# A change to a kernel

A Trainium2 kernel in raw Bass. Each change is traced through the code before it is run; then its result is given, and at the end why.

## The inputs

The reference program's inputs, by name, type and shape:

~~~text
x: float32 [4, 512, 256]
ctx_1024: float32 [4, 512, 256]
L0_xattn_Wq: float32 [256, 256]
L0_xattn_bq: float32 [256]
L0_xattn_Wk: float32 [256, 256]
L0_xattn_bk: float32 [256]
L0_xattn_Wv: float32 [256, 256]
L0_xattn_bv: float32 [256]
L0_xattn_Wo: float32 [256, 256]
L0_xattn_bo: float32 [256]
L0_ffn_norm_w: float32 [256]
L0_ffn_wq: float32 [256, 2048]
L0_ffn_keys: float32 [8, 64, 2, 128]
L0_ffn_expert_down: float32 [4096, 256]
L0_ffn_expert_up: float32 [4096, 256]
~~~

## The kernel

This version passes the check below. Parts that the changes do not touch are left out, as marked.

~~~python
import numpy as np
import concourse.bass as bass
from concourse import mybir
from contextlib import ExitStack
F32 = mybir.dt.float32
BF16 = mybir.dt.bfloat16
I32 = mybir.dt.int32
U32 = mybir.dt.uint32
ALU = mybir.AluOpType
ACT = mybir.ActivationFunctionType
AX = mybir.AxisListType
B, S, D = 4, 512, 256
NT = B * S
P = 128
KD = D // P
H, DK = 16, 16
HG = 4
NG = B * H // HG
TB = S // P
# ... lines 20 to 23 left out
MR = 2
EPS = 1e-5
FH, NK, TOPK = 8, 64, 16
NE = NK * NK
HP = FH * 2
JL = NE // P
TILES = NT // P
CH = 2
TC = CH * P
TK = 16
BPT = P // TK
PAIR = 2
# ... lines 36 to 39 left out
for _a, _n in enumerate(ROWS):
# ... lines 41 to 48 left out
        self.tensor, self.words, self.at = tensor, words, 0
    def take(self, words, dt=F32):
        a = self.at
        self.at += (words + 7) // 8 * 8
        assert self.at <= self.words, self.at
        v = self.tensor[:, a:a + words]
        return v if dt == F32 else v.bitcast(dt)
def build(nc, x, ctx_in, Wq, bq, Wk, bk, Wv, bv, Wo, bo, norm_w, wq, keys, down, up, out):
    ctx = ExitStack()
    with ctx:
        def sem(name):
            return ctx.enter_context(nc.semaphore(name))
# ... lines 61 to 67 left out
        mem = Arena(ctx.enter_context(nc.sbuf_tensor("mem", [P, WORDS], F32)), WORDS)
        psum = [ctx.enter_context(nc.psum_tensor(f"bank{i}", [P, 512], F32)) for i in range(8)]
# ... lines 70 to 88 left out
        wpos = mem.take(P)
        wres = mem.take(P)
        tok = mem.take(5 * P // 2, BF16).rearrange("p (c n) -> p c n", c=5)
# ... lines 92 to 98 stand in the diff
        cT = mem.take(KD * S).rearrange("p (k t) -> p k t", k=KD)
        proj = [mem.take(S) for _ in range(2)]
        rest = mem.take(S)
        part = [mem.take(3 * S // 2, BF16).rearrange("p (c t) -> p c t", c=3) for _ in range(2)]
        qst = [mem.take(HG * S // 2, BF16).rearrange("p (h t) -> p h t", h=HG) for _ in range(4)]
# ... lines 104 to 109 stand in the diff
        x1 = [mem.take(CH * D).rearrange("p (t d) -> p t d", t=CH) for _ in range(2)]
        y_sb = [mem.take(CH * D).rearrange("p (t d) -> p t d", t=CH) for _ in range(2)]
        rest_own = y_sb[0].rearrange("p t d -> p (t d)")
        xnT = [mem.take(KD * TC).rearrange("p (k t) -> p k t", k=KD) for _ in range(2)]
        w_sb = [mem.take(KD * D).rearrange("p (k n) -> p k n", k=KD) for _ in range(4)]
        Wq_sb, Wk_sb, Wv_sb, Wo_sb = w_sb
        bqk = mem.take(2 * KD).rearrange("p (w k) -> p w k", w=2)
        nw = mem.take(KD)
# ... lines 118 to 127 stand in the diff
        rstd = [mem.take(TB) for _ in range(2)]
        half = mem.take(TB)
        half_exp = mem.take(1)
# ... lines 131 to 145 stand in the diff
        oj = [mem.take(JL * TK // 2, BF16).rearrange("p (a c t) -> p a c t", a=TP, c=JL) for _ in range(2)]
# ... lines 147 to 157 stand in the diff
            n = n_tiles * len(TASKS)
            return [(first + t * (steps - first) // n, t // len(TASKS), *TASKS[t % len(TASKS)]) for t in range(n)]
# ... lines 160 to 166 stand in the diff
                  (0, "proj", (0, 1)), (0, "proj", (0, 2)), (0, "proj", (0, 3)), (0, "v", (0, 0)), (0, "v", (0, 1))]
        plan = []
        for g in range(SLOTS):
            b, r = g // HG, g % HG
# ... lines 171 to 185 left out
            if g % 2 == 0 and g >= choice_start(0):
# ... lines 187 to 189 left out
                if 1 <= tile <= NA:
                    ev.append((6, "tok", tile - 1))
            if g < JL // 2:
                ev.append((7, "down", g))
# ... lines 194 to 200 stand in the diff
            e = order[(name, index)]
            return e % 2, e // 2, psum[6 + e % 2]
        def wait_taken(eng, name, index):
            bank, n, _ = place(name, index)
            eng.wait_ge(misc_read[bank], n + 1)
        def wait_filled(eng, name, index):
            bank, n, ps = place(name, index)
            eng.wait_ge(misc_full[bank], n + 1)
            return ps, misc_read[bank]
# ... lines 210 to 230 left out
        pv_done = sem("pv_done")
        o_ev = sem("o_ev")
        nrm = sem("nrm")
        x_bo = sem("x_bo")
        e_stat = sem("e_stat")
        e_scale = sem("e_scale")
        e_fin = sem("e_fin")
        e_out = sem("e_out")
        x1_wr = [sem(f"x1_wr{i}") for i in range(2)]
        xn_wr = [sem(f"xn_wr{i}") for i in range(2)]
# ... lines 241 to 247 stand in the diff
        econst = sem("econst")
        iconst = sem("iconst")
        pcd = sem("pcd")
# ... lines 251 to 266 left out
        tok_wr = sem("tok_wr")
# ... lines 268 to 284 left out
        def parts_ready(eng, b, n):
            if b == 0 and n % 2:
                eng.wait_ge(split_own, 4 * (n // 2 + 1))
            else:
                eng.wait_ge(split, 4 * (pool_splits(b, n) + 1))
        def sim_filled(eng, tile):
            if isinstance(tile, int) and tile < NA:
                if tile >= 0:
                    wait_filled(eng, "sim", (tile, 1))
            else:
                eng.wait_ge(sim_mm, tile * 2 - (2 * NA - 2))
        def sim_taken(eng, tile):
            if isinstance(tile, int) and tile < NA:
                wait_taken(eng, "sim", (tile, 0))
                wait_taken(eng, "sim", (tile, 1))
            else:
                eng.wait_ge(sim_ev, tile * 2 - (2 * NA - 2))
        def tok_filled(eng, tile):
            if isinstance(tile, int) and tile < NA:
                if tile >= 0:
# ... lines 305 to 311 stand in the diff
            elif isinstance(c, int) and c < 16:
                if c >= 0:
                    eng.wait_ge(ow_rdy, c + 1 - sum(o < c for o in OWN))
            else:
                eng.wait_ge(ow_rdy, c + (1 - len(OWN)))
        def product_made(eng, k, q):
            if q % 2:
                eng.wait_ge(m_pool, k * 8 + (q // 2 + 1))
            else:
                eng.wait_ge(m_rdy, k * 8 + (q // 2 + 1))
        def at_least(eng, s, value):
            if isinstance(value, int) and value <= 0:
                return
            eng.wait_ge(s, value)
        class Steps:
# ... lines 327 to 332 left out
            def after(self, n):
                self.eng.wait_ge(self.s, n)
# ... lines 335 to 337 left out
            def restart(self):
                if self.n:
                    self.after(self.n)
                    self.eng.sem_clear(self.s)
# ... lines 342 to 361 stand in the diff
                par = (0 if kk0 is None else kk0) + sl
                now = {"tasks": [(t0 + t, kind, i) for s, t, kind, i in tasks if s == x],
                       "fetch": [t0 + (t + 1) for s, t, kind, i in tasks if s == x and (kind, i) == ("search", 4)],
                       "mult": [(t0 + (t + 1), x - s) for s, t, kind, i in tasks
                                if x - s in (0, 1) and (kind, i) == ("choose", 3)],
                       "sums": [(t0 + t, 2 * i // FH) for s, t, kind, i in tasks if s + 1 == x and kind == "search" and
# ... lines 368 to 374 stand in the diff
                now["turned"] = turned
                yield x % 16, k0 + sl, par % 2, kk, now
        def back(k, par, kk, q, lag):
# ... lines 378 to 387 left out
        def _(sp):
            def load_weight(n, src, done):
                sp.dma_start(w_sb[n], src.rearrange("(k p) n -> p k n", p=P)).then_inc(done, 16)
            def load_x(b):
                if b >= 3:
                    wait_taken(sp, "o", (b - 3, 1))
                sp.dma_start(x_sb[b % 3], x[b].rearrange("(t p) d -> p t d", p=P)).then_inc(x_ld[b % 3], 16)
# ... lines 395 to 401 left out
            def load_stacks(g):
# ... lines 403 to 405 left out
                if g >= 4:
                    sp.wait_ge(pv_done, 4 * (g - 3))
# ... lines 408 to 428 left out
            def store_half(b, e):
                n = 2 * b + e
                rows = slice(b * S + e * TC, b * S + (e + 1) * TC)
                sp.wait_ge(e_out, 2 * (n + 1))
                sp.dma_start(x1_d[rows, :].rearrange("(t p) d -> p t d", p=P), x1[e]).then_inc(x1_wr[e], 16)
                wait_taken(sp, "yT", (b, e))
                sp.dma_start(xn_d[:, :, rows], xnT[e]).then_inc(xn_wr[e], 16)
                if n == HBN - 1:
                    sp.dma_start(xn_d[:, :, NT:NT + P], xnT[e][:, :, TC - P:TC]).then_inc(xn_wr[e], 16)
            def load_sim_input(tile):
                if not isinstance(tile, int) or tile > 0:
                    sim_filled(sp, tile - 1)
                sp.dma_start(xs, xn_d[:, :, bass.ds(tile * P, P)]).then_inc(xs_ld, 16)
            def store_choice(tile):
                if isinstance(tile, int) and tile < NA:
                    wait_taken(sp, "tok", tile)
                else:
                    sp.wait_ge(tok_ev, tile - (NA - 1))
                sp.dma_start(tok_d[bass.ds(tile * P, P), :], tokS.rearrange("p b c t -> p (b c t)")).then_inc(tok_wr, 16)
# ... lines 448 to 458 left out
            sp.dma_start(bo_sb, bo.rearrange("(o n) -> o n", o=1).to_broadcast([P, D])).then_inc(o_ld, 16)
# ... lines 460 to 467 left out
            for g in range(SLOTS):
# ... lines 469 to 482 left out
                if g < JL // 2:
                    wait_taken(sp, "down", g)
                    sp.dma_start(downT_d[:, :, 2 * g:2 * g + 2, :], dT[g % 2]).then_inc(dT_wr[g % 2], 16)
                tile = (g + 1 - choice_start(0)) // 2
                if g == choice_start(tile) - 1 and 0 <= tile < NA:
                    for e in range(2):
                        sp.wait_ge(xn_wr[e], 16 * (tile // TB + 1))
# ... lines 490 to 503 stand in the diff
                    block_weighed(sp, (tile - 3) * BPT - 2)
# ... lines 505 to 521 stand in the diff
                          .then_inc(xr_ld, 16)
                    if q == 2 and on(kk, -1, 6):
                        at_least(sp, g_mm, k * 16)
                        sp.dma_start(xm[1 - par], xn_d[:, :, bass.ds((k + 1) * TC, TC)]).then_inc(xm_ld[1 - par], 16)
# ... lines 526 to 540 left out
        def _(pool):
# ... lines 542 to 544 left out
            nc.gpsimd.memset(place_of[:, 0:1], NK << LOW).then_inc(econst, 1)
# ... lines 546 to 548 left out
            nc.gpsimd.iota(pcode, pattern=[[0, FH], [1, NC]], base=8, channel_multiplier=0).then_inc(econst, 1)
# ... lines 550 to 583 left out
            def weight_parts(v):
                w, c = wpos, tok
                pool.wait_ge(dec_w, v + 1)
                tok_filled(pool, v - 1)
                steps.all()
                n = steps.count(nc.gpsimd.tensor_tensor(w, wf, one.to_broadcast([P, P]), ALU.mult))
                steps.after(n)
                n = steps.count(nc.gpsimd.tensor_scalar(w, w, 0.0, None, ALU.max))
                steps.after(n)
                n = steps.count(nc.gpsimd.tensor_copy(c[:, 2, :], w))
                steps.after(n)
                n = steps.count(nc.gpsimd.tensor_tensor(wres, w, c[:, 2, :], ALU.subtract))
                steps.after(n)
                n = steps.count(nc.gpsimd.tensor_copy(c[:, 3, :], wres))
                steps.after(n)
                nc.gpsimd.tensor_tensor(c[:, 4, :], wres, c[:, 3, :], ALU.subtract).then_inc(wsp, 1)
# ... lines 600 to 617 left out
            def second_scale(n):
                a, r, v1, v2, v3, s2 = chain
                base = 6 * n
                pool.wait_ge(e_stat, 4 * (n + 1))
                if n:
                    pool.wait_ge(e_out, 2 * n)
                nc.gpsimd.tensor_scalar(a, mve[:, :, 1], EPS, None, ALU.add).then_inc(e_scale, 1)
                pool.wait_ge(e_scale, base + 1)
                nc.gpsimd.tensor_tensor(r, a, half[:, 0:CH], ALU.pow).then_inc(e_scale, 1)
                pool.wait_ge(e_scale, base + 2)
                nc.gpsimd.tensor_tensor(v1, mve[:, :, 1], r, ALU.mult).then_inc(e_scale, 1)
                pool.wait_ge(e_scale, base + 3)
                nc.gpsimd.tensor_tensor(v2, v1, r, ALU.mult).then_inc(e_scale, 1)
                pool.wait_ge(e_scale, base + 4)
                nc.gpsimd.tensor_scalar(v3, v2, EPS, None, ALU.add).then_inc(e_scale, 1)
                pool.wait_ge(e_scale, base + 5)
                nc.gpsimd.tensor_tensor(v2, v3, half[:, 0:CH], ALU.pow).then_inc(e_scale, 1)
                pool.wait_ge(e_scale, base + 6)
                nc.gpsimd.tensor_tensor(s2, v2, r, ALU.mult).then_inc(e_fin, 1)
# ... lines 637 to 644 left out
            for i in range(4):
                pool.wait_ge(consts, 5 + i)
                nc.gpsimd.memset(kst[i][SK:SK + MR], 1.0).then_inc(consts, 1)
# ... lines 648 to 652 left out
            numbers = p_sb[2].rearrange("p h t -> p (h t)")[:, 0:P * PAIR].bitcast(I32).rearrange("p (c t) -> p c t", c=P)
            nc.gpsimd.iota(numbers, pattern=[[1, P], [0, PAIR]], base=0, channel_multiplier=0).then_inc(iconst, 1)
            pool.wait_ge(iconst, 1)
            nc.gpsimd.tensor_copy(iota, numbers).then_inc(iconst, 1)
            for g in range(SLOTS):
# ... lines 658 to 660 left out
                ends = g == choice_start(tile) + 1 and 0 <= tile < NA
# ... lines 662 to 671 left out
                        split_projection(b + 1, n)
                if r == 2 and b >= 1:
                    second_scale(2 * (b - 1))
# ... lines 675 to 685 stand in the diff
                i0, i1 = weighing(q, tokT[2 * (1 - par) + q // BPT])
                nc.gpsimd.tensor_tensor(ow[q % 2], i0, i1, ALU.mult).then_inc(ow_rdy, 1)
            def weigh_hidden(k, par, q):
# ... lines 689 to 691 left out
                nc.gpsimd.tensor_tensor(gm[q % 4], gm[q % 4], coef[par][:, 2 * q:2 * q + 2, :], ALU.mult)\
                  .then_inc(m_pool, 1)
            def run(*where):
# ... lines 695 to 700 stand in the diff
                    for tile, half in now["sums"]:
                        candidates(tile, half)
                    for tile in now["numbers"]:
                        expert_numbers(tile)
                    for tile, kind, i in now["tasks"]:
# ... lines 706 to 712 stand in the diff
            act.wait_ge(consts, 2)
            nc.scalar.activation(half_exp, ones[:, 0:1], ACT.Exp).then_inc(table, 1)
            def take(name, index):
# ... lines 716 to 718 left out
                if name in ("xT", "cT"):
# ... lines 720 to 722 left out
                    nc.scalar.copy(dst[:, :, e * TC:(e + 1) * TC], src).then_inc(done, 1)
# ... lines 724 to 731 left out
                elif name == "v":
                    b, e = index
                    if b >= 2:
                        act.wait_ge(pv_done, 16 * (b - 1))
# ... lines 736 to 741 left out
                elif name == "max":
                    if index >= 2:
                        act.wait_ge(mr_wr[index % 2], 16 * (index // 2))
                    nc.scalar.copy(mrow[index % 2][0:MR * HG, :], ps[0:MR * HG, 0:S // 2].bitcast(BF16)).then_inc(done, 1)
# ... lines 746 to 753 left out
                elif name == "yT":
# ... lines 755 to 757 left out
                    if b >= 1:
                        act.wait_ge(xn_wr[e], 16 * b)
# ... lines 760 to 763 left out
                elif name == "down":
                    src = ps[:, :].rearrange("p (k j e) -> p k j e", k=KD, j=2)
                    if index >= 2:
                        act.wait_ge(dT_wr[index % 2], 16 * (index // 2))
                    nc.scalar.copy(dT[index % 2], src).then_inc(done, 1)
                elif name == "sim":
                    tile, n = index
                    if tile and n == 0:
                        act.wait_ge(st1, FH * tile)
                    nc.scalar.copy(sim[:, n * 512:(n + 1) * 512], ps[:, :]).then_inc(done, 1)
                elif name == "tok":
                    if index:
                        act.wait_ge(tok_wr, 16 * index)
                    nc.scalar.copy(tokS, ps[:, 0:5 * P // 2].bitcast(BF16).rearrange("p (c b t) -> p b c t", c=5, b=BPT))\
                      .then_inc(done, 1)
                elif name == "wqT":
                    if index >= 1:
                        wait_taken(act, "wqk", index - 1)
                    nc.scalar.copy(wqT, ps[:, :].rearrange("p (c k f) -> p c k f", c=2, k=KD)).then_inc(done, 1)
                elif name == "kyT":
                    nc.scalar.copy(kyT, ps[:, 0:2 * NK].rearrange("p (c n) -> p c n", c=2)).then_inc(done, 1)
                elif name == "wqk":
                    src = ps[:, 0:KD * 2 * NK].rearrange("p (k n) -> p k n", k=KD)
                    nc.scalar.copy(wqk[:, :, index * 2 * NK:(index + 1) * 2 * NK], src).then_inc(done, 1)
                else:
                    raise ValueError(name)
            def probabilities(g, i):
# ... lines 791 to 793 left out
                if quad >= 3 and hh == 0:
                    act.wait_ge(pv_done, quad - 2)
                if quad == 2 and hh == 0:
# ... lines 797 to 819 stand in the diff
                    at_least(act, st1, tile * FH)
                nc.scalar.copy(sim[:, n * 512:(n + 1) * 512], psum[0][:, :]).then_inc(sim_ev, 1)
            def take_tok(tile):
                tok_filled(act, tile)
                act.wait_ge(tok_wr, tile * 16)
                nc.scalar.copy(tokS, psum[1][:, 0:5 * P // 2].bitcast(BF16).rearrange("p (c b t) -> p b c t", c=5, b=BPT))\
# ... lines 826 to 832 stand in the diff
                else:
                    nc.scalar.activation(bank, bank, ACT.Gelu).then_inc(g_act, 1)
            def take_coef(k, par, q):
# ... lines 836 to 839 left out
                src = psum[2 + q % 2][:, :].rearrange("p (t j) -> p j t", j=JL)
                nc.scalar.copy(coef[1 - par][:, :, q * TK:(q + 1) * TK], src).then_inc(c_ev, 1)
# ... lines 842 to 849 stand in the diff
                        gelu(k * 16 + q, q)
# ... lines 851 to 856 stand in the diff
                        take_tok(tile)
                    for tile, n in now["mult"]:
                        take_sim(tile, n)
            runs(act, run)
        @block.vector
        def _(dve):
# ... lines 863 to 880 left out
            def max_parts(g):
# ... lines 882 to 887 left out
                nc.vector.tensor_tensor(mres, n, m[:, :, 0, :], ALU.subtract).then_inc(mp_done, 1)
                dve.wait_ge(mp_done, 3 * g + 2)
                nc.vector.tensor_copy(m[:, :, 1, :], mres).then_inc(mp_done, 1)
            def normalise(g):
                ps, done = wait_filled(dve, "oT", g)
                if g >= 4 and g % 4 == 0:
                    wait_filled(dve, "aT", (g // 4 - 1, 1))
                v = ps[:, :].rearrange("p (t h c) -> p t h c", t=TB, h=HG)
                if g:
                    wait_taken(dve, "oT", g - 1)
                nc.vector.reciprocal(rden, v[:, :, :, DK]).then_inc(nrm, 1)
                dve.wait_ge(nrm, g + 1)
                r = g % HG
                o = attn[:, :, r * HG * DK:(r + 1) * HG * DK].rearrange("p t (h c) -> p t h c", h=HG)
                nc.vector.tensor_tensor(o, v[:, :, :, 0:DK], rden.unsqueeze(3).to_broadcast([P, TB, HG, DK]), ALU.mult)\
                  .then_inc(done, 1)
            def residual(b, e):
                n = 2 * b + e
                ps, done = wait_filled(dve, "o", (b, e))
                dve.wait_ge(x_bo, b + 1)
                if b:
                    dve.wait_ge(x1_wr[e], 16 * b)
                nc.vector.tensor_tensor(x1[e], ps[:, :].rearrange("p (t d) -> p t d", t=CH),
                                        x_sb[b % 3][:, e * CH:(e + 1) * CH, :], ALU.add).then_inc(done, 1)
                wait_taken(dve, "o", (b, e))
                for t in range(CH):
                    nc.vector.bn_stats(st6e[:, t, :], x1[e][:, t, :]).then_inc(e_stat, 1)
                if n:
                    dve.wait_ge(e_fin, n)
                for t in range(CH):
                    dve.wait_ge(e_stat, 4 * n + t + 1)
                    nc.vector.bn_aggr(mve[:, t, :], st6e[:, t, :]).then_inc(e_stat, 1)
            def second_norm(b, e):
                n = 2 * b + e
                if n == 0:
                    dve.wait_ge(split_own, 8)
                dve.wait_ge(e_fin, n + 1)
                dve.wait_ge(e_stat, 4 * (n + 1))
                if b:
                    wait_filled(dve, "yT", (b - 1, e))
                for t in range(CH):
                    nc.vector.tensor_scalar(y_sb[e][:, t, :], x1[e][:, t, :], mve[:, t, 0:1], chain[5][:, t:t + 1],
                                            ALU.subtract, ALU.mult).then_inc(e_out, 1)
# ... lines 931 to 1011 left out
            def choose_experts(tile, kind, i):
                if kind == "search":
                    search(tile, i)
                elif kind == "candidates":
                    return
                elif kind == "choose":
                    choose(tile, i)
                elif kind == "keys":
                    make_keys(tile)
                else:
                    extract(i)
                    if i == 3:
                        decode(tile)
# ... lines 1025 to 1040 left out
            for g in range(SLOTS):
                b, r = g // HG, g % HG
                for i in range(16):
# ... lines 1044 to 1058 left out
                    if r == 2 and b >= 1 and i in (13, 15):
                        second_norm(b - 1, (i - 13) // 2)
                    for tile, kind, n in choice.get((g, i), []):
# ... lines 1062 to 1074 stand in the diff
                    dve.wait_ge(tokT_ld[r], ((k + 1) * 2 + q // BPT) * 4 + (16 - 4 * r))
                at_least(dve, c_mm, c - 1)
                block_weighed(dve, c - 2)
# ... lines 1078 to 1088 left out
                    nc.vector.tensor_tensor(ow[q % 2], i0, i1, ALU.mult).then_inc(ow_own, 1)
            def weigh_hidden(k, par, q):
                dve.wait_ge(g_act, k * 16 + (q + 1))
# ... lines 1092 to 1098 stand in the diff
                dve.wait_ge(xr_ld, k * 16)
                nc.vector.tensor_tensor(xr, psum[1][:, :].rearrange("p (t d) -> p t d", t=CH), xr, ALU.add)\
                  .then_inc(fin_add, 1)
            def run(*where):
                for q, k, par, kk, now in walk(*where):
# ... lines 1104 to 1109 stand in the diff
                        choose_experts(*task)
# ... lines 1111 to 1117 stand in the diff
            def mm(o, l, r, first=True, last=True):
                return nc.tensor.matmul(o, l, r, start=first, stop=last)
            def turn(o, i, ident):
                return nc.tensor.transpose(o, i, ident)
            def event(name, index):
                bank, n, ps = place(name, index)
                if n:
                    pe.wait_ge(misc_read[bank], n)
                if name in ("xT", "cT"):
# ... lines 1127 to 1132 left out
                    for k in range(KD):
                        for t in range(CH):
                            last = turn(ps[:, k * TC + t * P:k * TC + (t + 1) * P],
                                        src[:, e * CH + t, k * P:(k + 1) * P], identf)
                elif name == "proj":
# ... lines 1138 to 1143 left out
                    for k in range(KD):
                        last = mm(ps[:, :], w[:, k, n4 // 2 * P:(n4 // 2 + 1) * P], src[:, k, :], k == 0, k == KD - 1)
                elif name == "v":
# ... lines 1147 to 1150 left out
                    for t in range(CH):
                        o = ps[:, t * D:(t + 1) * D]
                        for k in range(KD):
                            last = mm(o, cT[:, k, (e * CH + t) * P:(e * CH + t + 1) * P], Wv_sb[:, k, :], k == 0, k == KD - 1)
                elif name == "max":
# ... lines 1156 to 1158 left out
                    for t in range(TB):
                        last = turn(psb[0:MR * HG, t * P:(t + 1) * P], mpart[g % 2][:, t].rearrange("p c h -> p (c h)"), identb)
                elif name == "oT":
                    g = index
                    pe.wait_ge(o_ev, g + 1)
                    for t in range(TB):
                        last = turn(ps[:, t * P:(t + 1) * P], oT[g % 2][:, t * P:(t + 1) * P], identf)
                elif name == "aT":
# ... lines 1167 to 1169 left out
                    for k in range(KD):
                        for t in range(CH):
                            last = turn(ps[:, k * TC + t * P:k * TC + (t + 1) * P],
# ... lines 1173 to 1206 left out
                elif name == "wqk":
                    wait_taken(pe, "wqT", index)
                    wait_taken(pe, "kyT", index)
                    for k in range(KD):
                        for c in range(2):
                            last = mm(ps[:, (k * 2 + c) * NK:(k * 2 + c + 1) * NK], wqT[:, c, k, :], kyT[:, c, :])
                elif name == "sim":
# ... lines 1214 to 1218 left out
                    for k in range(KD):
                        last = mm(ps[:, :], xs[:, k, :], wqk[:, k, n * 512:(n + 1) * 512], k == 0, k == KD - 1)
                elif name == "tok":
# ... lines 1222 to 1224 left out
                    for c in range(5):
                        last = turn(psb[:, c * P:(c + 1) * P], tok[:, c, :], identb)
                last.then_inc(misc_full[bank], 1)
            def scores(g, i):
# ... lines 1229 to 1234 left out
                mm(psum[n % 3][:, :], qst[g % 4][0:SK, hh, t * P:(t + 1) * P], kst[g % 4][0:SK, hh, :]).then_inc(s_full, 1)
# ... lines 1236 to 1244 left out
            def values(quad):
                g, t = quad // TB, quad % TB
                b, r = g // HG, g % HG
                pe.wait_ge(p_ready, 4 * (quad + 1))
                if t == 0:
                    if g:
                        pe.wait_ge(o_ev, g)
                    wait_taken(pe, "v", (b, 0))
                    wait_taken(pe, "v", (b, 1))
                for hh in range(HG):
                    last = mm(psum[5][32 * hh:32 * hh + 32, :], v_sb[b % 2][:, t, r * HG + hh, :], p_sb[quad % 3][:, hh, :],
                              t == 0, t == TB - 1)
                last.then_inc(pv_done, 1)
# ... lines 1258 to 1261 left out
            for g in range(SLOTS):
                for i in range(16):
# ... lines 1264 to 1266 left out
                        turned_scores(g - 2, i)
                    if g < NG:
                        scores(g, i)
# ... lines 1270 to 1278 stand in the diff
                at_least(pe, sim_ev, tile * 2 + (n - 2 * NA))
                for k in range(KD):
                    last = mm(psum[0][:, :], xs[:, k, :], wqk[:, k, n * 512:(n + 1) * 512], k == 0, k == KD - 1)
                last.then_inc(sim_mm, 1)
            def turn_numbers(tile, k, q):
# ... lines 1284 to 1288 left out
                for c in range(5):
                    last = turn(psb[:, c * P:(c + 1) * P], tok[:, c, :], identb)
                last.then_inc(tok_mm, 1)
            def coefficients(k, q):
# ... lines 1293 to 1296 left out
                for t in range(TK):
                    for w in range(3):
                        a, e = t // PAIR, t % PAIR
                        last = mm(psum[2 + q % 2][:, t * JL:(t + 1) * JL], oh[q % 2][:, a, :, e], ow[q % 2][:, w, a, :, e],
                                  w == 0, w == 2)
                last.then_inc(c_mm, 1)
# ... lines 1303 to 1308 stand in the diff
                    at_least(pe, g_act, k * 16 + (q - 1))
                else:
# ... lines 1311 to 1317 stand in the diff
                if kk == 0 and q % 4 == 0:
                    pe.wait_ge(up_ld[q // 4], 16)
# ... lines 1320 to 1322 left out
                for j in range(2):
                    for c in range(KD):
                        last = mm(psum[6][:, c * TC:(c + 1) * TC], up_sb[:, 2 * q + j, c * P:(c + 1) * P], gm[q % 4][:, j, :],
                                  q == 0 and j == 0 and c == 0, q == 15 and j == 1 and c == KD - 1)
                last.then_inc(o_mm, 1)
            def turn_output(k, turned):
                pe.wait_ge(ot_ev, k)
                at_least(pe, tok_ev, turned - (NA - 1))
                at_least(pe, fin_add, k - 1)
                for t in range(CH):
# ... lines 1333 to 1340 stand in the diff
                        hidden(k, kk, par, q)
# ... lines 1342 to 1347 stand in the diff
                    for tile in now["turn"]:
                        turn_numbers(tile, k, q)
                    if q == 3 and on(kk, 1, 8):
                        turn_output(k, now["turned"])
                    for tile, n in now["mult"]:
                        similarities(tile, n)
# ... lines 1354 to 1357 left out
def kernel(**inputs):
# ... lines 1359 to 1362 left out
    for name in _INS:
        a = np.ascontiguousarray(inputs[name])
        arrays[f"in_{name}"] = a
        args.append(nc.dram_tensor(f"in_{name}", a.shape, mybir.dt.from_np(a.dtype), kind="ExternalInput").ap())
# ... lines 1367 to 1370 left out
~~~

## The check

Each version is built for the chip and then run in the instruction-level simulator with its race detector on. The run must end, and the outputs must be finite and agree with the reference within bounds. A version can fail by a data race, a semaphore race, a deadlock, NaN or inf, wrong values, a read of memory that it has not written, or a refusal by the build. The simulator fills memory that was never written with NaN and refuses most reads of bytes that still belong to an earlier tile. The race detector takes semaphore waits and drains, with what follows from them, as order. Queue order serves between TensorE's matmuls and transposes, except in the row-tile case below; on another engine it does not order a compute instruction's write after an earlier compute instruction's read, whatever the distance. It also counts as data races, when nothing orders them, two engines on one PSUM bank and 32-partition quadrant, reads included; two matmuls from different row tiles of one tiling mode into one bank and quadrant; and two Pool instructions in which different Q7 cores both read or both write the same 16 partitions, the cores being counted from each operand's start partition. A wait on an engine's compute instruction covers its earlier compute instructions. Most reads of SBUF or PSUM bytes last written under another tensor's name are refused, padding included.

## Change 1, to the kernel above

~~~diff
--- before.py
+++ after.py
@@ -92,7 +92,6 @@
         tokS = mem.take(5 * P // 2, BF16).rearrange("p (b c t) -> p b c t", b=BPT, c=5)
         iota = mem.take(P * PAIR // 2, BF16).rearrange("p (c t) -> p c t", c=P)
         mark = mem.at
-        x_sb = [mem.take(TB * D).rearrange("p (t d) -> p t d", t=TB) for _ in range(3)]
         c_sb = [mem.take(TB * D).rearrange("p (t d) -> p t d", t=TB) for _ in range(2)]
         xn_sb = mem.take(TB * D).rearrange("p (t d) -> p t d", t=TB)
         xT = mem.take(KD * S).rearrange("p (k t) -> p k t", k=KD)
@@ -104,6 +103,18 @@
         kst = [mem.take(HG * S // 2, BF16).rearrange("p (h t) -> p h t", h=HG) for _ in range(4)]
         v_sb = [mem.take(TB * H * 32).rearrange("p (t h c) -> p t h c", t=TB, h=H) for _ in range(2)]
         p_sb = [mem.take(HG * S).rearrange("p (h t) -> p h t", h=HG) for _ in range(3)]
+        nmx = [mem.take(TB * HG).rearrange("p (t h) -> p t h", t=TB) for _ in range(2)]
+        mres = mem.take(TB * HG).rearrange("p (t h) -> p t h", t=TB)
+        mpart = [mem.take(TB * MR * HG // 2, BF16).rearrange("p (t c h) -> p t c h", t=TB, c=MR) for _ in range(2)]
+        mrow = [mem.take(S // 2, BF16) for _ in range(2)]
+        dn_sb = [mem.take(2 * D).rearrange("p (j d) -> p j d", j=2) for _ in range(2)]
+        dT = [mem.take(KD * 2 * P).rearrange("p (k j e) -> p k j e", k=KD, j=2) for _ in range(2)]
+        wq_sb = [mem.take(KD * 2 * P).rearrange("p (k n) -> p k n", k=KD) for _ in range(2)]
+        ky_sb = [mem.take(2 * P).rearrange("p (c d) -> p c d", c=2) for _ in range(2)]
+        wqT = mem.take(2 * KD * P).rearrange("p (c k f) -> p c k f", c=2, k=KD)
+        kyT = mem.take(2 * NK).rearrange("p (c n) -> p c n", c=2)
+        tail = mem.at
+        x_sb = [mem.take(TB * D).rearrange("p (t d) -> p t d", t=TB) for _ in range(3)]
         oT = [mem.take(S) for _ in range(2)]
         attn = mem.take(TB * D).rearrange("p (t d) -> p t d", t=TB)
         aT = mem.take(KD * S).rearrange("p (k t) -> p k t", k=KD)
@@ -118,10 +129,6 @@
         bvT = mem.take(KD)
         bo_sb = mem.take(D)
         ones = mem.take(P)
-        nmx = [mem.take(TB * HG).rearrange("p (t h) -> p t h", t=TB) for _ in range(2)]
-        mres = mem.take(TB * HG).rearrange("p (t h) -> p t h", t=TB)
-        mpart = [mem.take(TB * MR * HG // 2, BF16).rearrange("p (t c h) -> p t c h", t=TB, c=MR) for _ in range(2)]
-        mrow = [mem.take(S // 2, BF16) for _ in range(2)]
         rden = mem.take(TB * HG).rearrange("p (t h) -> p t h", t=TB)
         st6 = mem.take(TB * 6).rearrange("p (t c) -> p t c", t=TB)
         mv = mem.take(TB * 2).rearrange("p (t c) -> p t c", t=TB)
@@ -131,15 +138,8 @@
         st6e = mem.take(CH * 6).rearrange("p (t c) -> p t c", t=CH)
         mve = mem.take(CH * 2).rearrange("p (t c) -> p t c", t=CH)
         chain = [mem.take(CH) for _ in range(6)]
-        dn_sb = [mem.take(2 * D).rearrange("p (j d) -> p j d", j=2) for _ in range(2)]
-        dT = [mem.take(KD * 2 * P).rearrange("p (k j e) -> p k j e", k=KD, j=2) for _ in range(2)]
-        wq_sb = [mem.take(KD * 2 * P).rearrange("p (k n) -> p k n", k=KD) for _ in range(2)]
-        ky_sb = [mem.take(2 * P).rearrange("p (c d) -> p c d", c=2) for _ in range(2)]
-        wqT = mem.take(2 * KD * P).rearrange("p (c k f) -> p c k f", c=2, k=KD)
-        kyT = mem.take(2 * NK).rearrange("p (c n) -> p c n", c=2)
         mem.at = mark
-        downT = mem.take(KD * JL * P).rearrange("p (k j e) -> p k j e", k=KD, j=JL)
-        up_sb = mem.take(JL * D).rearrange("p (j d) -> p j d", j=JL)
+        tokT = [mem.take(5 * P // 2, BF16).rearrange("p (b c t) -> p b c t", b=BPT, c=5) for _ in range(4)]
         coef = [mem.take(JL * TC).rearrange("p (j t) -> p j t", j=JL) for _ in range(2)]
         xm = [mem.take(KD * TC).rearrange("p (k t) -> p k t", k=KD) for _ in range(2)]
         oh = [mem.take(P * TK // 2, BF16).rearrange("p (a c t) -> p a c t", a=TP, c=P) for _ in range(2)]
@@ -147,11 +147,14 @@
         ow = [mem.take(3 * JL * TK // 2, BF16).rearrange("p (w a c t) -> p w a c t", w=3, a=TP, c=JL)
               for _ in range(2)]
         gm = [mem.take(2 * TC).rearrange("p (j t) -> p j t", j=2) for _ in range(4)]
-        tokT = [mem.take(5 * P // 2, BF16).rearrange("p (b c t) -> p b c t", b=BPT, c=5) for _ in range(4)]
+        assert mem.at <= tail
+        downT = mem.take(KD * JL * P).rearrange("p (k j e) -> p k j e", k=KD, j=JL)
+        up_sb = mem.take(JL * D).rearrange("p (j d) -> p j d", j=JL)
         outT = mem.take(KD * TC).rearrange("p (k t) -> p k t", k=KD)
         xr = mem.take(CH * D).rearrange("p (t d) -> p t d", t=CH)
-        SLOTS = NG + 5
-        NA = 6
+        SLOTS = NG + 2
+        NA = 5
+        LAST = NA - 1
         TASKS = ([("search", h) for h in range(FH)] +  [("choose", s) for s in range(4)] +
                  [("keys", 0)] + [("extract", s) for s in range(4)])
         def spread(n_tiles, first, steps):
@@ -160,7 +163,9 @@
         def choice_start(tile):
             return 2 * HG + 2 * tile
         choice = {}
-        for _t in range(NA):
+        for _n in range(FH):
+            choice.setdefault((choice_start(LAST) + (4 + 7 * _n // 2) // 16, (4 + 7 * _n // 2) % 16), []).append((LAST, *TASKS[_n]))
+        for _t in range(LAST):
             for _s, _, _kind, _i in spread(1, 5, 32):
                 choice.setdefault((choice_start(_t) + _s // 16, _s % 16), []).append((_t, _kind, _i))
         before = [(0, "xT", (0, 0)), (0, "xT", (0, 1)), (0, "cT", (0, 0)), (0, "cT", (0, 1)), (0, "proj", (0, 0)),
@@ -194,7 +199,10 @@
             if g < HP // 2:
                 ev += [(9, "wqT", g), (10, "kyT", g), (15, "wqk", g)]
             plan.append(sorted(ev, key=lambda e: e[0]))
-        order = {(n, i): e for e, (_, n, i) in enumerate(before + [e for s in plan for e in s])}
+        END = [(0, "oT", NG - 1), (0, "aT", (B - 1, 0)), (0, "aT", (B - 1, 1)), (0, "o", (B - 1, 0)), (0, "o", (B - 1, 1)),
+               (4, "yT", (B - 1, 0)), (5, "yT", (B - 1, 1)), (13, "tok", LAST)]
+        SIM_AT = (2, 4)
+        order = {(n, i): e for e, (_, n, i) in enumerate(before + [e for s in plan for e in s] + END)}
         misc_full = [sem("misc_full0"), sem("misc_full1")]
         misc_read = [sem("misc_read0"), sem("misc_read1")]
         def place(name, index):
@@ -241,7 +249,6 @@
         dT_wr = [sem(f"dT_wr{i}") for i in range(2)]
         dn_ld = [sem(f"dn_ld{i}") for i in range(2)]
         wq_ld = [sem(f"wq_ld{i}") for i in range(2)]
-        phase = sem("phase")
         HBN = 8
         dt_ld = [sem(f"dt_ld{i}") for i in range(4)]
         up_ld = [sem(f"up_ld{i}") for i in range(4)]
@@ -305,7 +312,7 @@
                     wait_filled(eng, "tok", tile)
             else:
                 eng.wait_ge(tok_mm, tile - (NA - 1))
-        OWN = [q for q in range(16) if q % 3 != 0]
+        OWN = [q for q in range(16) if q % 3 == 2]
         def block_weighed(eng, c):
             if isinstance(c, int) and c in OWN:
                 eng.wait_ge(ow_own, OWN.index(c) + 1)
@@ -342,20 +349,19 @@
                     self.n = 0
         def runs(eng, run):
             run(-1, 3, NA, 4, -1)
-            with eng.Fori(0, 2) as i:
-                run(i * 2 + 2, 2, i * 3 + (NA + 4), 3, None)
+            run(2, 4, NA + 4, TILES - NA - 4, 2)
             run(6, 1, TILES, 0, 6)
             run(7, 1, TILES, 0, 7)
             run(8, 1, TILES, 0, 8)
         def on(k, lo, hi):
             return k is None or lo <= k <= hi
-        FEW = 5
+        FEW = 3
         def walk(k0, n_slots, t0, n_tiles, kk0):
             tasks = spread(n_tiles, 0, 16 * n_slots)
             if kk0 == -1:
-                tasks = [(16 * n // FEW if n < FEW else 16 + 32 * (n - FEW) // (len(tasks) - FEW), *tasks[n][1:])
+                tasks = [(11 + 5 * n // FEW if n < FEW else 16 + 32 * (n - FEW) // (len(tasks) - FEW), *tasks[n][1:])
                          for n in range(len(tasks))]
-            turned = t0 - 2 if kk0 in (None, 6) else t0 - 1
+            turned = t0 - 2 if kk0 in (2, 6) else t0 - 1
             for x in range(16 * n_slots):
                 sl = x // 16
                 kk = None if kk0 is None else kk0 + sl
@@ -368,7 +374,7 @@
                                 2 * (i + 1) % FH == 0],
                        "numbers": [t0 + t for s, t, kind, i in tasks if s + 1 == x and (kind, i) == ("choose", 0)],
                        "turn": [t0 + t for s, t, kind, i in tasks if s + 3 == x and (kind, i) == ("extract", 3)]}
-                if x == 2 and kk0 in (None, 6):
+                if x == 2 and kk0 in (2, 6):
                     now["turn"].insert(0, t0 - 1)
                 if now["turn"]:
                     turned = now["turn"][-1]
@@ -490,14 +496,6 @@
                     load_sim_input(tile)
                 if g == choice_start(tile) and 1 <= tile <= NA:
                     store_choice(tile - 1)
-            for s in (*x1_wr, xn_wr[0]):
-                sp.wait_ge(s, 16 * B)
-            sp.wait_ge(xn_wr[1], 16 * (B + 1))
-            for s in dT_wr:
-                sp.wait_ge(s, 16 * (JL // 4))
-            sp.wait_ge(tok_wr, 16 * NA)
-            sp.sem_inc(phase, 1)
-            sp.wait_ge(phase, 5)
             def load_choice(tile, r):
                 if isinstance(tile, int):
                     block_weighed(sp, (tile - 3) * BPT - 1)
@@ -505,17 +503,41 @@
                     at_least(sp, oh_rdy, (tile - 3) * BPT * 2)
                 sp.wait_ge(tok_wr, (tile + 1) * 16)
                 sp.dma_start(tokT[r].rearrange("p b c t -> p (b c t)"), tok_d[bass.ds(tile * P, P), :]).then_inc(tokT_ld[r], 16)
-            load_choice(0, 0)
-            load_sim_input(NA)
-            load_choice(1, 1)
             JQ = JL // 4
-            for i in range(4):
+            def load_down(i):
                 sp.dma_start(downT[:, :, i * JQ:(i + 1) * JQ, :], downT_d[:, :, i * JQ:(i + 1) * JQ, :]).then_inc(dt_ld[i], 16)
-            for i in range(4):
+            def load_up(i):
                 src = up.rearrange("(p j) d -> p j d", j=JL)[:, i * JQ:(i + 1) * JQ, :]
                 sp.dma_start(up_sb[:, i * JQ:(i + 1) * JQ, :], src).then_inc(up_ld[i], 16)
+            for d in dT_wr:
+                sp.wait_ge(d, 16 * (JL // 4))
+            sp.wait_ge(pv_done, 4 * NG)
+            load_choice(0, 0)
+            load_choice(1, 1)
+            load_sim_input(NA)
+            load_down(0)
+            load_down(1)
+            def end(q):
+                if q == 4:
+                    store_half(B - 1, 0)
+                    store_half(B - 1, 1)
+                if q == 5:
+                    for d in x1_wr:
+                        sp.wait_ge(d, 16 * B)
+                    sp.wait_ge(xn_wr[0], 16 * B)
+                    sp.wait_ge(xn_wr[1], 16 * (B + 1))
+                    load_up(0)
+                    load_down(2)
+                    load_up(1)
+                    load_down(3)
+                    load_up(2)
+                    load_up(3)
+                if q == 13:
+                    store_choice(LAST)
             def run(*where):
                 for q, k, par, kk, now in walk(*where):
+                    if kk == -1:
+                        end(q)
                     if q == 0 and on(kk, 1, 8):
                         at_least(sp, out_wr, (k - 1) * 16)
                         sp.dma_start(xr, x1_d[bass.ds((k - 1) * TC, TC), :].rearrange("(t p) d -> p t d", p=P))\
@@ -675,11 +697,13 @@
                     second_scale(2 * (b - 1) + 1)
                 if r == 3 and b < B:
                     shift_x(b)
-                if ends:
+                if ends and tile != LAST:
                     weight_parts(tile)
-            pool.wait_ge(e_fin, 2 * B)
-            pool.sem_inc(phase, 1)
-            pool.wait_ge(phase, 5)
+            def end(q):
+                if q in (0, 1):
+                    second_scale(2 * (B - 1) + q)
+                if q == 9:
+                    weight_parts(LAST)
             def weigh(c, par, q):
                 pool.wait_ge(oh_rdy, c * 2 + 1)
                 at_least(pool, c_mm, c - 1)
@@ -695,6 +719,8 @@
                 for q, k, par, kk, now in walk(*where):
                     if on(kk, -1, 6) and not (kk == -1 and q in OWN):
                         weigh((k + 1) * 16 + q, par, q)
+                    if kk == -1:
+                        end(q)
                     k1, p1, kk1, q1 = back(k, par, kk, q, 1)
                     if on(kk1, 0, 7) and q1 % 2:
                         weigh_hidden(k1, p1, q1)
@@ -706,7 +732,6 @@
                         if (kind, i) == ("extract", 3):
                             weight_parts(tile)
                 steps.restart()
-            steps.restart()
             runs(pool, run)
         @block.scalar
         def _(act):
@@ -797,23 +822,23 @@
                     act.wait_ge(iconst, 2)
                 nc.scalar.activation(p_sb[quad % 3][:, hh, :], psum[3 + n % 2][:, :], ACT.Exp, scale=DK ** -0.5)\
                   .then_inc(p_ready, 1)
+            def take_average(g):
+                act.wait_ge(pv_done, 4 * (g + 1))
+                if g >= 2:
+                    bank, n, _ = place("oT", g - 2)
+                    act.wait_ge(misc_full[bank], n + 1)
+                nc.scalar.copy(oT[g % 2], psum[5][:, :]).then_inc(o_ev, 1)
             for _, name, index in before:
                 take(name, index)
             for g in range(SLOTS):
                 for i in range(16):
                     if 2 <= g < NG + 2:
                         probabilities(g - 2, i)
-                    if i == 2 and 3 <= g < NG + 3:
-                        act.wait_ge(pv_done, 4 * (g - 2))
-                        if g >= 5:
-                            bank, n, _ = place("oT", g - 5)
-                            act.wait_ge(misc_full[bank], n + 1)
-                        nc.scalar.copy(oT[(g - 3) % 2], psum[5][:, :]).then_inc(o_ev, 1)
+                    if i == 2 and g >= 3:
+                        take_average(g - 3)
                     for _, name, index in [e for e in plan[g] if e[0] == i]:
                         take(name, index)
-            wait_taken(act, "yT", (B - 1, 1))
-            act.sem_inc(phase, 1)
-            act.wait_ge(phase, 5)
+            take_average(NG - 1)
             def take_sim(tile, n):
                 act.wait_ge(sim_mm, tile * 2 - (2 * NA - 1 - n))
                 if n == 0:
@@ -826,7 +851,7 @@
                   .then_inc(tok_ev, 1)
             def gelu(g, q):
                 act.wait_ge(g_mm, g + 1)
-                bank = psum[4 + q % 2][:, :]
+                bank = psum[4 + 3 * (q % 2)][:, :]
                 if q % 2:
                     at_least(act, o_mm, g - 3)
                     nc.scalar.activation(gm[q % 4], bank.rearrange("p (j t) -> p j t", j=2), ACT.Gelu).then_inc(g_act, 1)
@@ -842,8 +867,11 @@
             def take_out(k):
                 act.wait_ge(o_mm, k * 16)
                 nc.scalar.copy(outT, psum[6][:, :].rearrange("p (k t) -> p k t", k=KD)).then_inc(ot_ev, 1)
-            take_sim(NA, 0)
-            take_sim(NA, 1)
+            def end(q):
+                for _, name, index in [e for e in END if e[0] == q]:
+                    take(name, index)
+                if q - 1 in SIM_AT:
+                    take_sim(NA, SIM_AT.index(q - 1))
             def run(*where):
                 for q, k, par, kk, now in walk(*where):
                     if on(kk, 0, 7):
@@ -851,6 +879,8 @@
                     k1, p1, kk1, q1 = back(k, par, kk, q, 1)
                     if on(kk1, -1, 6):
                         take_coef(k1, p1, q1)
+                    if kk == -1:
+                        end(q)
                     if q == 2 and on(kk, 1, 8):
                         take_out(k)
                     for tile in now["turn"]:
@@ -1062,13 +1092,19 @@
                         if (kind, n) == ("search", 0):
                             steps.restart()
                         choose_experts(tile, kind, n)
-            dve.wait_ge(e_out, 4 * B)
-            dve.sem_inc(phase, 1)
-            dve.wait_ge(phase, 5)
+            normalise(NG - 1)
+            def end(q):
+                if q in (1, 2):
+                    residual(B - 1, q - 1)
+                if q in (2, 3):
+                    second_norm(B - 1, q - 2)
+                if 1 <= q <= len(TASKS) - FH:
+                    choose_experts(LAST, *TASKS[FH + q - 1])
             dve.wait_ge(iconst, 2)
-            nc.vector.tensor_copy(psum[7][:, 0:P], iota.rearrange("p c t -> p (c t)").bitcast(F32)).then_inc(iconst, 1)
+            dve.wait_ge(o_ev, NG)
+            nc.vector.tensor_copy(psum[5][:, 0:P], iota.rearrange("p c t -> p (c t)").bitcast(F32)).then_inc(iconst, 1)
             dve.wait_ge(iconst, 3)
-            numbers = psum[7][:, 0:P].bitcast(BF16).rearrange("p (c t) -> p c t", c=P)
+            numbers = psum[5][:, 0:P].bitcast(BF16).rearrange("p (c t) -> p c t", c=P)
             def one_hots(k, par, kk, q):
                 c, r = (k + 1) * 16 + q, 2 * (1 - par) + q // BPT
                 if q % BPT == 0:
@@ -1092,7 +1128,7 @@
                 if q == 0:
                     dve.wait_ge(c_ev, (k + 1) * 16)
                 at_least(dve, o_mm, k * 16 + (q - 3))
-                nc.vector.tensor_tensor(gm[q % 4], psum[4 + q % 2][:, :].rearrange("p (j t) -> p j t", j=2),
+                nc.vector.tensor_tensor(gm[q % 4], psum[4 + 3 * (q % 2)][:, :].rearrange("p (j t) -> p j t", j=2),
                                         coef[par][:, 2 * q:2 * q + 2, :], ALU.mult).then_inc(m_rdy, 1)
             def add_residual(k):
                 dve.wait_ge(fin_mm, k)
@@ -1104,6 +1140,8 @@
                     k1, p1, kk1, q1 = back(k, par, kk, q, 1)
                     if on(kk, -1, 6):
                         one_hots(k, par, kk, q)
+                    if kk == -1:
+                        end(q)
                     if on(kk1, 0, 7) and q1 % 2 == 0:
                         weigh_hidden(k1, p1, q1)
                     for task in now["tasks"]:
@@ -1111,7 +1149,6 @@
                     if q == 4 and on(kk, 1, 8):
                         add_residual(k)
                 steps.restart()
-            steps.restart()
             runs(dve, run)
         @block.tensor
         def _(pe):
@@ -1270,9 +1307,7 @@
                     quad = 4 * (g - 2) + i // 4 - 1
                     if i % 4 == 1 and 0 <= quad < 4 * NG:
                         values(quad)
-            wait_filled(pe, "yT", (B - 1, 1))
-            pe.sem_inc(phase, 1)
-            pe.wait_ge(phase, 5)
+            values(4 * NG - 1)
             def similarities(tile, n):
                 if n == 0:
                     pe.wait_ge(xs_ld, tile * 16 + 16)
@@ -1303,6 +1338,9 @@
             def hidden(k, kk, par, q):
                 if kk == 0 and q % 4 == 0:
                     pe.wait_ge(dt_ld[q // 4], 16)
+                if kk == 0 and q == 0:
+                    wait_taken(pe, "yT", (B - 1, 1))
+                    wait_taken(pe, "tok", LAST)
                 if q == 0:
                     pe.wait_ge(xm_ld[par], (k - par) * 8 + 16)
                 if q % 2:
@@ -1311,7 +1349,7 @@
                     at_least(pe, m_rdy, k * 8 + q // 2)
                 for j in range(2):
                     for c in range(KD):
-                        last = mm(psum[4 + q % 2][:, j * TC:(j + 1) * TC], downT[:, c, 2 * q + j, :], xm[par][:, c, :],
+                        last = mm(psum[4 + 3 * (q % 2)][:, j * TC:(j + 1) * TC], downT[:, c, 2 * q + j, :], xm[par][:, c, :],
                                   c == 0, c == KD - 1)
                 last.then_inc(g_mm, 1)
             def output(k, kk, q):
@@ -1333,8 +1371,11 @@
                     for c in range(KD):
                         last = turn(psum[1][:, t * D + c * P:t * D + (c + 1) * P], outT[:, c, t * P:(t + 1) * P], identf)
                 last.then_inc(fin_mm, 1)
-            similarities(NA, 0)
-            similarities(NA, 1)
+            def end(q):
+                for _, name, index in [e for e in END if e[0] == q]:
+                    event(name, index)
+                if q in SIM_AT:
+                    similarities(NA, SIM_AT.index(q))
             def run(*where):
                 for q, k, par, kk, now in walk(*where):
                     if on(kk, 0, 7):
@@ -1342,6 +1383,8 @@
                     k1, p1, kk1, q1 = back(k, par, kk, q, 1)
                     if on(kk1, -1, 6):
                         coefficients(k1, q1)
+                    if kk == -1:
+                        end(q)
                     k2, p2, kk2, q2 = back(k, par, kk, q, 2)
                     if on(kk2, 0, 7):
                         output(k2, kk2, q2)
~~~

### Trace

1. Hunks in order.
- Arena: `x_sb` moves behind a new `tail`. `nmx`, `mres`, `mpart`, `mrow`, `dn_sb`, `dT`, `wq_sb`, `ky_sb`, `wqT`, `kyT` move before it. `tokT` goes first after `mark`; `downT` and `up_sb` go after `gm`.
- `SLOTS` 21 to 18, `NA` 6 to 5, `LAST` = 4; of the `TASKS` of tile 4 only the searches stay in the slots.
- `END` lists the last misc events (banks 6, 7); `SIM_AT` places the similarities.
- `phase` is removed on five engines.
- `OWN` becomes q % 3 == 2; `runs` loses its Fori; `FEW` is 3.
- SP: early loads, `end(q)` with stores and the remaining loads.
- Pool: `end` runs `second_scale` and `weight_parts(LAST)`.
- ACT: `take_average`; hidden banks 4 and 5 become 4 and 7; `end`.
- DVE: `end` runs `residual`, `second_norm` and the remaining choice; numbers move from psum[7] to psum[5].
- PE: `values(63)` after the loop, waits in `hidden`, `end`.

2. Space, in words from `mark`. Before `tail`: 2048 + 1024 + 1024 + 1024 + 1024 + 512 + 1536 + 4096 + 4096 + 4096 + 6144 = 26624, then 592, 1024, 1024, 1024, 512, 512, 128, giving tail = 31440. After the reset: 1280 + 16384 + 1024 + 2048 + 512 + 1536 + 2048 = 24832, so `assert mem.at <= tail` holds. `downT` is 24832 to 33024, `up_sb` to 41216, `outT` to 41728, `xr` to 42240.

3. Do the early `downT` loads hit live data? Quarter 0 is 24832–25856 and 28928–29952; quarter 1 is 25856–26880 and 29952–30976. They cover `p_sb[2]`, `nmx` to part of `mrow[0]`, `dT[1]`, `wq_sb`, `ky_sb` and part of `wqT`. SP waits `dT_wr` and `pv_done` at 4 * NG, which covers all of PE's earlier reads. `x_sb[0]`, used by batch 3, is 31440–32464 and meets only quarters 2 and 3. These are issued at q == 5, behind the `x1_wr` and `xn_wr` waits, which come after `residual(3, *)`. `up_sb` over `x1` and `xnT` sits behind the same waits. These overlaps are ordered.

4. PSUM. Is psum[5] free for the numbers? `dve.wait_ge(o_ev, NG)` follows ACT's last read of bank 5 and, through `pv_done`, PE's last write. Hidden work uses 4 and 7 in `hidden`, `gelu` and `weigh_hidden` alike. Bank 7 carries END events until PE waits `wait_taken(pe, "yT", (B - 1, 1))` and `wait_taken(pe, "tok", LAST)`; these are the last two of `order`, one per bank. That covers both misc banks before PE reuses them.

5. Similarities of tile 5. PE at q = 2 needs `xs_ld` 96, six loads, and SP issues the sixth before its run. n = 1 at q = 4 needs `sim_ev` 1, given by ACT at q = 3. ACT's `st1` wait is 40: five tiles of eight searches, the last at step 28 of slots 16 and 17. The counts agree.

6. Do the END events block? At q = 0 PE issues oT(15), two aT, two o. ACT takes both aT at its q = 0; DVE has done `normalise(15)`. DVE step 1 needs `c_mm` 0, so `residual(3, 0)` runs. Pool at q = 0 weighs block 0, then `second_scale(6)` waits `e_stat` 28, met by that residual. The printed lines show no cycle here.

7. Next, the DVE order in `end`:
`if q in (1, 2): residual(B - 1, q - 1)` comes before `if q in (2, 3): second_norm(B - 1, q - 2)`.
At q = 1: `residual(3, 0)`, n = 6. At q = 2: `residual(3, 1)`, n = 7, and then `second_norm(3, 0)`, n = 6. At q = 3: `second_norm(3, 1)`. The residual of half 1 therefore precedes the norm of half 0.

8. Does the second residual destroy anything the first norm still needs? `residual` ends with `nc.vector.bn_aggr(mve[:, t, :], ...)`, and `mve` is a single buffer, `mve = mem.take(CH * 2)`, not one per half. `second_norm` reads `mve[:, t, 0:1]` as the mean to subtract. The guard in `residual` is `if n: dve.wait_ge(e_fin, n)`: for n = 7 it needs `e_fin` 7, which says only that Pool has read the variances for n = 6 and made the scale. Nothing says that DVE has read the mean. So `mve` receives half 1's mean before half 0's norm reads it.

9. Is that read ordered after the overwrite? For n = 7, `e_stat` starts at 28. The two `bn_stats` take it to 30, and the two `bn_aggr`, behind waits of 29 and 30, take it to 32. `second_norm(3, 0)` waits `e_fin` 7 and `e_stat` 4 * (6 + 1) = 28. Both were met before the two `bn_aggr` instructions were issued, so neither wait covers their writes at 31 and 32. The only other wait is `wait_filled(dve, "yT", (2, 0))`, an older event. Between the aggregation of t = 1 and the `tensor_scalar` nothing else is issued by these functions. The Trainium skill's VectorE page says that the drain does not make a same-engine read-after-write safe, and names a stale `[P,1]` scalar operand as the measured case. The check takes waits and drains, not queue order, as order on this engine.

10. Could Pool supply the order? `second_scale(7)` waits `e_stat` 32 and `e_out` 14, but the 14 is what `second_norm(3, 0)` itself produces. `e_fin` 7 comes from `second_scale(6)`, which waited only for 28. No path leads from the second `bn_aggr` pair to the norm's read.

11. Values too: with the intended order the subtracted mean belongs to half 0. Here it is half 1's mean in place, with half 0's scale in `chain[5]`. Every token of the first half of batch 3 would be normalised with another token's mean. The numbers would stay finite and go into `xnT[0]` and `xn_d`. The main loop places `second_norm` at i = 13 and 15; its residual lines are left out, so its interleaving is not visible.

12. Remaining places. `choose_experts(LAST, *TASKS[8..16])` runs at q = 1 to 9, and Pool's `weight_parts(LAST)` at q = 9 waits `dec_w`. The tok event comes at 13 and its store at 13. Tiles are 5–8, then 9–15, sixteen in all. With `OWN` at q % 3 == 2, the lists in `block_weighed` and the weighers use the same list. The removed `steps.restart()` calls leave the count running to the next restart; the deciding lines of `Steps` are partly left out.

13. Forecast: the first fault on every schedule is the unordered pair on `mve`, `bn_aggr` of `residual(3, 1)` against the `tensor_scalar` of `second_norm(3, 0)`. The race detector should report it. Wrong values in batch 3 are the second consequence, seen only if the race were let through. No build refusal or deadlock was found earlier.

Verdict before the run: it fails with a data race (chance of passing: 4 in 100).

### Result

The version failed with a data race.

~~~text
RaceCondition: Single-core race (core 0)
READ(mem) without proper synchronization with prior op WRITE(mem) which is DVE instruction #1234, but this READ is only synchronized with DVE instructions through #1233.
Prior Instruction I-6140 : DVE BNStatsAggregate wait:S[e_stat]>=29 out=[dt.float32@mem_set+52368:[[53200, 128], [1, 2]]] in=[dt.float32@mem_set+52352:[[53200, 128], [1, 6]]]  update:S[e_stat]++1
Current Instruction I-6146 : DVE TensorScalarPtr wait:S[misc_full0]>=68 out=[dt.float32@mem_set+47768:[[53200, 128], [1, 256]]] in=[dt.float32@mem_set+46744:[[53200, 128], [1, 256]], dt.float32@mem_set+52368:[[53200, 128], [1, 1]], dt.float32@mem_set+52416:[[53200, 128], [1, 1]]] op0=AluOpType.subtract reverse0=False op1=AluOpType.mult reverse1=False apply_transpose=False is_tensor_scalar_addr=False is_scalar_tensor_tensor=False is_tensor_tensor_scan=False negate_second_output=False  update:S[e_out]++1
~~~

## Trying a fix

Steps 8 and 9 found this. I-6140, waiting `e_stat` 29, is `residual(3, 1)`'s first `bn_aggr`; I-6146 is `second_norm(3, 0)`'s first `tensor_scalar`, reading the same `mve` at 52368. Half 0's norm must precede residual 1; a wait alone would keep the wrong mean.

~~~diff
--- before.py
+++ after.py
@@ -1095,8 +1095,8 @@
             normalise(NG - 1)
             def end(q):
+                if q in (2, 3):
+                    second_norm(B - 1, q - 2)
                 if q in (1, 2):
                     residual(B - 1, q - 1)
-                if q in (2, 3):
-                    second_norm(B - 1, q - 2)
                 if 1 <= q <= len(TASKS) - FH:
                     choose_experts(LAST, *TASKS[FH + q - 1])
~~~

Half 0's norm now waits for `e_stat` 28 after its own aggregation. Residual 1 overwrites `mve` only behind `wait_taken(dve, "o", (b, e))`, a wait on its own add, which covers the earlier norm. Of the calls in DVE's `end`, Pool's `second_scale(6)` needs only residual 0, and `second_scale(7)` gets `e_out` 14 and `e_stat` 32, so no cycle appears. The remaining risk is a fault in the early loads or left-out lines that this race hid. Chance of passing: 80 in 100.

The patched version passed the check.

The run confirms that the swap cures the fault: half 0's norm now reads its own mean; the patched version was not run on a chip. The `end` calls, early loads and bank changes stay. What it gives up: residual 1's add and `bn_stats` now stand behind the norm's wait for `e_fin` 7, which formerly held only its `bn_aggr`.

## Why change 1 failed

The rule that decides the case comes from the check: queue order on the vector engine orders neither a read after a write nor a write after an earlier read; a wait must cover the access, directly or through a later compute instruction of that engine, or a drain must stand between. A chip would likely be harmed too (not run): half 1's mean stands in `mve` while `chain[5]` keeps half 0's scale. In the main loop `second_norm` stands at i = 13 and 15; the place of `residual` is left out, so its protection cannot be named.

The trace in hindsight. The forecast was right. Steps 7 to 9 decided it and hold. Step 12 rested in part, on the removed `steps.restart()` calls, on left-out lines of `Steps`. The wrong mean of step 11 is the same fault, and the patched version lacks it. The patched version keeps the space, bank and count changes of steps 2 to 6, so the check found nothing in them.

To carry over. When calls that share a single buffer are moved or reordered, trace one trip in which both halves are active. Check that each value is consumed before the next half overwrites it, and that waits or drains order both the read after the write it needs and the next write after that read; a wait on a later compute instruction of the same engine serves too.
